# A change to a kernel

A Trainium2 kernel in raw Bass. Each change is traced through the code before it is run; then its result is given, and at the end why.

## The inputs

From the reference program:

~~~python
kernel_name = 'mk_gps_d1_gnn_r8_93bc4c'
~~~

The reference program's inputs, by name, type and shape:

~~~text
x: float32 [6250, 256]
src: int32 [106250]
dst: int32 [106250]
edge_weight: float32 [106250]
edge_weight_n2: float32 [106250]
L0_gnn_weight_low: float32 [256, 256]
L0_gnn_weight_high: float32 [256, 256]
L0_gnn_weight_mlp: float32 [256, 256]
L0_gnn_att_vec_low: float32 [256, 1]
L0_gnn_att_vec_high: float32 [256, 1]
L0_gnn_att_vec_mlp: float32 [256, 1]
L0_gnn_att_vec: float32 [3, 3]
L0_mix_w_qkv: float32 [256, 768]
L0_mix_b_qkv: float32 [768]
L0_mix_kln_g: float32 [32]
L0_mix_kln_b: float32 [32]
L0_mix_vln_g: float32 [32]
L0_mix_vln_b: float32 [32]
L0_mix_w1: float32 [256, 256]
L0_mix_b1: float32 [256]
L0_mix_w2: float32 [256, 256]
L0_mix_b2: float32 [256]
L0_ffn_attention_mask: float32 [8, 1, 1, 512]
L0_ffn_wr: float32 [256, 1]
L0_ffn_br: float32 [1]
L0_ffn_w1: float32 [256, 1024]
L0_ffn_b1: float32 [1024]
L0_ffn_w2: float32 [1024, 256]
L0_ffn_b2: float32 [256]
~~~

## The kernel

This version passes the check below. Parts that the changes do not touch are left out, as marked.

~~~python
from contextlib import ExitStack
import concourse.bass as bass
from concourse import mybir
F32 = mybir.dt.float32
F16 = mybir.dt.float16
I32 = mybir.dt.int32
U16 = mybir.dt.uint16
BF16 = mybir.dt.bfloat16
ALU = mybir.AluOpType
ACT = mybir.ActivationFunctionType
AX = mybir.AxisListType
P = 128
BK = 64
HALF = 16
H1, H2 = 13, 8
HG = 6
BB = 30
GS = 10
GROUPS = BB // GS
# ... lines 20 to 26 stand in the diff
    return bass.ds(start, size)
def wait(eng, sem, value):
    if isinstance(value, int) and value <= 0:
        return
    eng.wait_ge(sem, value)
def build(nc, a, out):
    N, D = a["x"].shape
    E = a["src"].shape[0]
    HID = a["L0_ffn_w1"].shape[1]
    T = -(-N // P)
    TAIL = N - (T - 1) * P
    NB = 2 * T
    KD = D // P
    KF = HID // P
    HEADS, HC = 8, 32
# ... lines 42 to 45 left out
    G = -(-E // (P * BB))
# ... lines 47 to 50 left out
    UNITS = GC // 2
    STEPS = PR * UNITS
    CAP = 2 * STEPS
# ... lines 54 to 63 stand in the diff
    NW = 26
    FOUR = 4
    NQ = -(-T // FOUR)
    MIX = NQ + 1
    SPILL = 2
# ... lines 69 to 75 stand in the diff
        sems = {}
        def S(name):
            if name not in sems:
                sems[name] = ctx.enter_context(nc.semaphore(name))
# ... lines 80 to 86 stand in the diff
            for m in shape[1:]:
                n *= m
            width = n if dt in (F32, I32) else -(-n // 2)
            assert at + width <= AW, (at, shape)
            flat = arena_a[0:shape[0], at:at + width]
            if dt != F32:
                flat = flat.bitcast(dt)
# ... lines 94 to 97 left out
        class Region:
            def __init__(self, at):
                self.at = at
            def take(self, shape, dt=F32):
                t = place_at(self.at, shape, dt)
                n = 1
                for m in shape[1:]:
                    n *= m
                self.at += n if dt in (F32, I32) else -(-n // 2)
                return t
        base = sb("base", [P, T * D])
        side = sb("side", [P, T * D])
        spare = T * D - GS * P
        r1 = Region(0)
        raw = r1.take([P, 4, SLOTS])
        bkt = r1.take([P, SLOTS], BF16)
        MIXED = r1.at
# ... lines 115 to 130 left out
        diag = r1.take([P, NB])
        rankf = r1.take([P, GROUPS * NB], F16)
        stage_rec = r1.take([P, 2, GC * 4])
# ... lines 134 to 139 stand in the diff
        wlow = r2.take([P, KD, D])
        whigh = r2.take([P, KD, D])
        att_rows = r2.take([P, 2, D])
# ... lines 143 to 149 stand in the diff
        keyf = r2.take([P, 4, T])
        cand = r2.take([P, 15])
        cnt = r2.take([P, 15])
        thr = r2.take([P, 2, 5])
        mask = r2.take([P, T])
        assert r2.at <= SORTED
# ... lines 156 to 162 stand in the diff
        lg_prod = r2.take([P, 2, D])
        fh = r2.take([P, KF, P])
        lead = {"base": 0, "side": 0}
        def lead_take(where, shape, dt=F32):
            n = 1
            for m in shape[1:]:
                n *= m
            width = n if dt in (F32, I32) else -(-n // 2)
            at = lead[where]
            lead[where] = at + width
            assert lead[where] <= spare
            flat = (base if where == "base" else side)[0:shape[0], at:at + width]
            if dt != F32:
                flat = flat.bitcast(dt)
            if len(shape) == 2:
                return flat
            names = "abcd"[:len(shape) - 1]
            return flat.rearrange(f"p ({' '.join(names)}) -> p {' '.join(names)}", **dict(zip(names, shape[1:])))
# ... lines 181 to 202 left out
        ddi = lead_take("base", [P, G], I32)
        dlo = lead_take("base", [P, G], I32)
# ... lines 205 to 211 stand in the diff
        bqkv = lead_take("side", [P, 3 * D])
        wkv = lead_take("side", [P, KD, 2 * D])
        wq = lead_take("side", [P, KD, D])
# ... lines 215 to 218 left out
        free = ht[:, :, :, :, :].rearrange("p a k u n -> p (a k u n)")
        rest = free[:, 0:2 * D]
        part = free[:, 2 * D:3 * D].bitcast(BF16)
# ... lines 222 to 228 left out
        atm = lead_take("base", [P, KD, D])
# ... lines 230 to 286 stand in the diff
        const_1_5 = sb("const_1_5", [P, 1])
# ... lines 288 to 293 left out
        bank = [ctx.enter_context(nc.psum_tensor(f"bank{i}", [P, 512], F32)) for i in range(8)]
# ... lines 295 to 311 left out
        def parity(a, par):
            return a % 2 if isinstance(a, int) else par
        def tiles_of(a):
# ... lines 315 to 343 stand in the diff
            return v.rearrange("(t p) d -> p t d", p=P)
# ... lines 345 to 348 left out
        def _(sp):
            sp.wait_ge(S("raw_padded"), 3)
            for k, name in ((0, "src"), (3, "dst"), (1, "edge_weight"), (2, "edge_weight_n2")):
# ... lines 352 to 354 left out
                with nc.allow_non_contiguous_dma(reason="the few edges beyond whole columns"):
                    sp.dma_start(dst[:, 0:FULL], v[0:FULL * P].rearrange("(p t) -> p t", p=P)).then_inc(sem, 16)
                    sp.dma_start(dst[0:REST, FULL:FULL + 1], v[FULL * P:E].rearrange("(p t) -> p t", t=1)).then_inc(sem, 16)
            sp.dma_start(wqkv[:, :, :], a["L0_mix_w_qkv"].rearrange("(k p) n -> p k n", p=P)).then_inc(S("qkv_loaded"), 16)
            sp.dma_start(bqkv[:, :], a["L0_mix_b_qkv"].rearrange("(o n) -> o n", o=1).to_broadcast([P, 3 * D])).then_inc(S("qkv_loaded"), 16)
            def load_x(a, par):
                wait(sp, S("xn_ready"), a - 1)
                sp.sem_inc(S("sp_tick"), 1)
# ... lines 363 to 367 left out
            def store_xn(a):
                sp.wait_ge(S("xn_ready"), a + 1)
                sp.sem_inc(S("sp_tick"), 1)
                if tiles_of(a) == 1:
                    sp.dma_start(tail_rows(xn_dram), xs[0:TAIL, 0, :]).then_inc(S("xn_stored"), 16)
                else:
                    sp.dma_start(quad_rows(xn_dram, a), xs[:, :, :]).then_inc(S("xn_stored"), 16)
            load_x(0, 0)
            sp.dma_start(b2m, a["L0_mix_b2"].rearrange("(o n) -> o n", o=1).to_broadcast([P, D])).then_inc(S("b2_loaded"), 16)
            sp.dma_start(b2f, a["L0_ffn_b2"].rearrange("(o n) -> o n", o=1).to_broadcast([P, D])).then_inc(S("b2_loaded"), 16)
            load_x(1, 1)
            cols = dict(reason="biases by partition")
            sp.dma_start(att_mlp[:, :], a["L0_gnn_att_vec_mlp"].rearrange("d o -> o d").to_broadcast([P, D])).then_inc(S("w_loaded"), 16)
            sp.dma_start(br[:, :], a["L0_ffn_br"].rearrange("(o n) -> o n", o=1).to_broadcast([P, 1])).then_inc(S("w_loaded"), 16)
# ... lines 382 to 403 left out
            def load_mix(a, par):
                wait(sp, S("l3_ready"), a - 1)
                sp.sem_inc(S("sp_tick"), 1)
                one = tiles_of(a) == 1
# ... lines 408 to 411 left out
                wait(sp, S("mix_sum"), a)
                sp.sem_inc(S("sp_tick"), 1)
                wait(sp, S("mxt_done"), 2 * a)
                sp.sem_inc(S("sp_tick"), 1)
                if one:
                    sp.dma_start(xs[0:TAIL, 0, :], tail_rows(xn_dram)).then_inc(S("mix_loaded"), 16)
                else:
                    sp.dma_start(xs[:, :, :], quad_rows(xn_dram, a)).then_inc(S("mix_loaded"), 16)
# ... lines 420 to 425 left out
            for k, name in enumerate(("L0_gnn_att_vec_low", "L0_gnn_att_vec_high")):
                sp.dma_start(att_rows[:, k, :], a[name].rearrange("d o -> o d").to_broadcast([P, D])).then_inc(S("rows_loaded"), 16)
# ... lines 428 to 457 stand in the diff
                sp.dma_start(out[t0 * P:full * P, :].rearrange("(t p) d -> p t d", p=P),
# ... lines 459 to 462 left out
        def _(pool):
            def const(ins):
                ins.then_inc(S("const"), 1)
            pool.memset(raw[:, 0, :].bitcast(I32)[:, FULL:SLOTS], NB * BK).then_inc(S("raw_padded"), 1)
            pool.memset(raw[:, 3, :].bitcast(I32)[:, FULL:SLOTS], 0).then_inc(S("raw_padded"), 1)
# ... lines 468 to 495 left out
            def piece(ins):
# ... lines 497 to 515 left out
            def scatter(g, par):
                pool.wait_ge(S("rec_staged"), g + 1)
                pool.sem_inc(S("pool_tick"), 1)
                pool.wait_ge(S("idx_ready"), g + 1)
                pool.sem_inc(S("pool_tick"), 1)
                for u in range(UNITS):
                    pool.indirect_dma_start(
                        rec_dram, bass.IndirectOffsetOnAxis(ap=idx[0:PR, par, u:u + 1], axis=0),
                        stage_rec[0:PR, par, u * 8:(u + 1) * 8], None).then_inc(S(f"scattered{par}"), 16)
# ... lines 525 to 546 stand in the diff
        @block.vector
        def _(dve):
            chain = [0]
            def step(ins, do_wait=True):
                chain[0] += 1
                ins.then_inc(S("dve_step"), 1)
                if do_wait:
                    dve.wait_ge(S("dve_step"), chain[0])
# ... lines 555 to 562 left out
            for half in range(2):
                c0, n = half * SLOTS // 2, SLOTS // 2 // HG
                for k, (o, w) in enumerate(((oh1, H1), (oh2, H2))):
                    ov = o.rearrange("p (g h j) -> p g h j", h=w, j=HG)[:, half * n:(half + 1) * n]
                    for v in range(w):
                        dve.tensor_scalar(ov[:, :, v, :], h12[:, k, c0:c0 + n * HG].rearrange("p (g j) -> p g j", j=HG), float(v), None,
                                          ALU.is_equal).then_inc(S("digits_ready"), 1)
# ... lines 570 to 578 left out
            step(dve.tensor_scalar(neg98[:, :], ident[:, NB:NB + 1], -1.0, None, ALU.mult), False)
            step(dve.tensor_copy(bkt[:, :], digit[:, 0, :]), False)
# ... lines 581 to 587 stand in the diff
            prod4 = prod[:, :, :].rearrange("p (s j) b -> p s j b", s=GROUPS)
            same4 = same[:, :, :].rearrange("p (s j) k -> p s j k", s=GROUPS)
# ... lines 590 to 596 left out
            def find_ties(g):
                b = bkt3[:, ds(g * GROUPS, GROUPS), :]
                dve.tensor_tensor(same4, b.unsqueeze(3).to_broadcast([P, GROUPS, GS, GS]),
                                  b.unsqueeze(2).to_broadcast([P, GROUPS, GS, GS]), ALU.is_equal).then_inc(S("same_set"), 1)
# ... lines 601 to 608 left out
            def place(g, par):
# ... lines 610 to 612 left out
                with nc.allow_low_precision(reason="whole numbers below 2 ** 13, one of a bucket's and at most nine ties"):
                    dve.tensor_tensor(prod[:, :, 0:H], prod[:, :, 0:H], prod[:, :, H:2 * H], ALU.add).then_inc(S("prod_half"), 1)
                    dve.wait_ge(S("prod_half"), g + 1)
                    dve.tensor_reduce(posi[:, :], prod[:, :, 0:H], AX.X, ALU.add).then_inc(S("pos_set"), 1)
                dve.wait_ge(S("pos_set"), g + 1)
                dve.tensor_scalar(gci[:, :], posi[:, :], GC - 1, None, ALU.bitwise_and).then_inc(S("cell_set"), 1)
# ... lines 619 to 621 left out
                if isinstance(g, int) and g == G - 1:
                    step(dve.tensor_tensor(p32[:, par, :], posi[:, :], gci[:, :], ALU.subtract))
                    dve.tensor_tensor(p32[:, par, :], p32[:, par, :], pad_off[:, :], ALU.add).then_inc(S("pos_ready"), 1)
# ... lines 625 to 698 left out
            def mix_out(a, par):
# ... lines 700 to 709 left out
                dve.tensor_tensor(xl[:, par, 0:m, :], side[:, ds(FOUR * a * D, m * D)].rearrange("p (t d) -> p t d", d=D),
                                  att_mlp[:, :].unsqueeze(1).to_broadcast([P, m, D]), ALU.mult).then_inc(S("l3_prod"), 1)
                dve.wait_ge(S("l3_prod"), a + 1)
                dve.tensor_reduce(l3[:, ds(FOUR * a, m)], xl[:, par, 0:m, :], AX.X, ALU.add).then_inc(S("l3_ready"), 1)
            def slot(g, par, kv, ln, post, mix, mixed):
                more = not isinstance(g, int) or g + 1 < G
                first = isinstance(g, int) and g == 0
# ... lines 717 to 732 left out
                if is_batch(g):
                    cells(g)
# ... lines 735 to 740 stand in the diff
                    ln_moments(ln, 1 - par)
# ... lines 742 to 795 left out
            def fold_w1():
                dve.wait_ge(S("w1p_done"), 1)
# ... lines 798 to 803 stand in the diff
                    wv = wqkv[:, k, :].rearrange("p (h s c) -> p h s c", h=HEADS, s=3)[:, :, 1:3, :]
                    mk = wmean[:, k * 16:(k + 1) * 16].rearrange("p (h s) -> p h s", s=2)
                    step(dve.tensor_reduce(mk, wv, AX.X, ALU.add))
# ... lines 807 to 812 left out
                dve.sem_inc(S("wkv_ready"), 1)
# ... lines 814 to 821 left out
            dve.tensor_reduce(hcnt[0:M, :, :].rearrange("p b k -> p (b k)"), hsel[0:M, :, :], AX.X, ALU.add).then_inc(S("hist_split"), 1)
# ... lines 823 to 831 left out
            dve.tensor_scalar(diag[0:NB, :], ident[0:NB, 0:NB], lpo[0:NB, 0:1], None, ALU.mult).then_inc(S("diag_ready"), 1)
# ... lines 833 to 836 left out
            dve.tensor_tensor_scan(incl[0:NR, :], runs_all[0:NR, :], ones_f[0:NR, 0:G], 0.0, ALU.add, ALU.mult).then_inc(S("totals_ready"), 1)
# ... lines 838 to 856 left out
            dve.sem_inc(S("bkv_ready"), 1)
# ... lines 858 to 860 left out
            dve.scalar_tensor_tensor(delta[0:NR, :], excl[0:NR, :], gstart[0:NR, 0:1], lposs[0:NR, :],
                                     ALU.add, ALU.subtract).then_inc(S("delta_ready"), 1)
            step(dve.tensor_copy(pclip[:, :], bank[6][0:1, 128:128 + NR]))
# ... lines 864 to 905 stand in the diff
                    ins.then_inc(S("pa"), 1)
                    dve.wait_ge(S("pa"), n0 + k)
                if isinstance(i, int) and i == 0:
# ... lines 909 to 919 left out
                dve.tensor_reduce(sg[:, 5, 0:1], sg[:, 3, :], AX.X, ALU.min).then_inc(S("att_in"), 1)
# ... lines 921 to 933 left out
                dve.sem_inc(S("dve_tick"), 1)
# ... lines 935 to 938 left out
                dve.tensor_scalar(nri[:, 1:2], nri[:, 0:1], -1.0, float(0x5F3759DF), ALU.mult, ALU.add).then_inc(S("x1_guess"), 1)
            def post_b(i):
                dve.wait_ge(S("x1_rs"), i + 1)
                wait(dve, S("xt_psum"), i)
                dve.tensor_scalar(x2n[:, :], x1[:, :], mv[:, 0:1], nr[:, 4:5], ALU.subtract, ALU.mult).then_inc(S("x2_ready"), 1)
# ... lines 944 to 948 left out
                dve.tensor_scalar(wall[:, ds(i, 1)], nr[:, 5:6], br[:, 0:1], None, ALU.add).then_inc(S("w_ready"), 1)
                dve.wait_ge(S("w_ready"), i + 1)
# ... lines 951 to 968 stand in the diff
            step(dve.tensor_copy(wkey[:, 0:T - 1], wall[:, 0:T - 1]))
            dve.wait_ge(S("w_masked"), 1)
            wb = wkey[:, :].bitcast(I32)
# ... lines 972 to 980 left out
            for part in range(2):
                key = keyf[:, 0 if part == 0 else 2, :]
                for r in range(4):
# ... lines 984 to 987 left out
                    dve.tensor_reduce(cnt[:, :], cmpb[:, :, :], AX.X, ALU.add).then_inc(S("cnt_ready"), 1)
# ... lines 989 to 1027 left out
        def _(act):
            def quotients(g, s, par):
# ... lines 1030 to 1036 left out
                flat = quot.rearrange("p j q -> p (j q)")
# ... lines 1038 to 1086 left out
            def slot(g, par, kv, ln, post, mix, mixed):
                more = not isinstance(g, int) or g + 1 < G
                pairs = pairs_of(kv) if kv is not None else pairs_of(mix) if mix is not None else ()
                done, ready = ("xt_done", "xt_ready") if kv is not None else ("mxt_done", "mxt_ready")
# ... lines 1091 to 1128 left out
            def gelu(i, part):
                act.wait_ge(S("f1_psum"), 2 * i + part + 1)
                for f in range(part * KF // 2, (part + 1) * KF // 2):
# ... lines 1132 to 1138 stand in the diff
                    ins = act.activation(aggt[:, k, :, :].rearrange("p v (h n) -> p v h n", h=2),
                                         bank[2][:, k * D:(k + 1) * D].rearrange("p (h v n) -> p v h n", h=2, v=2), ACT.Copy)
                ins.then_inc(S("aggt_ready"), 1)
                act.wait_ge(S("lh_psum"), i)
                wait(act, S("lh_used"), i - 1)
# ... lines 1144 to 1165 left out
            def scale_y(a):
                act.wait_ge(S("y_psum"), a + 1)
                act.wait_ge(S("w_ready"), a + 1)
                act.activation(side[:, ds(a * D, D)], bank[7][:, 0:D], ACT.Copy, scale=wall[:, ds(a, 1)]).then_inc(S("y_ready"), 1)
            def stage(i, here, before1, before2, before3):
                if before1:
                    sums(i)
# ... lines 1173 to 1179 stand in the diff
                if not here:
                    scale_y(i - 3)
                    gelu(i - 2, 0)
                    newton(i)
                    gelu(i - 2, 1)
                    return
                if before1:
                    newton(i)
                if before3:
                    scale_y(i - 3)
                if before2:
                    gelu(i - 2, 0)
                    gelu(i - 2, 1)
# ... lines 1193 to 1206 left out
        def _(pe):
            def mm(out_, lhsT, rhs, start, stop, **kw):
                return pe.matmul(out_, lhsT, rhs, start=start, stop=stop, **kw)
            def ranks(g):
                pe.wait_ge(S("oh_ready"), g + 1)
                wait(pe, S("idx_ready"), g - 1)
# ... lines 1213 to 1225 left out
            for g in range(G):
                if g % (G // 2) == 0:
                    pe.wait_ge(S("digits_ready"), (H1 + H2) * (1 + g // (G // 2)))
# ... lines 1229 to 1239 left out
            mm(bank[6][0:NR, 32:32 + G], before_f[0:NR, 0:NR], runs[0:NR, :], True, True).then_inc(S("lpos_ready"), 1)
            pe.wait_ge(S("diag_ready"), 1)
            ranks(0)
            pe.wait_ge(S("totals_ready"), 1)
            mm(bank[6][0:NR, 64:65], before_f[0:NR, 0:NR], incl[0:NR, G - 1:G], True, True)
# ... lines 1245 to 1250 stand in the diff
                sv = steps[:, :].rearrange("p (u q) -> p u q", u=UNITS)
                dg = dig[:, :, :].rearrange("p g c -> p (g c)")
# ... lines 1253 to 1255 left out
            def permute(g, s, par):
                pe.wait_ge(S("quot_ready"), GROUPS * g + s + 1)
                pe.wait_ge(S("cellrec_ready"), GROUPS * g + s + 1)
                if s == 0:
                    wait(pe, S("rec_staged"), g)
                moved = bank[1][:, par * P:(par + 1) * P]
                for j in range(GS):
                    ins = mm(moved, quots[s][:, j, :], cellrec[:, s * GS + j, :], s == 0 and j == 0, s == GROUPS - 1 and j == GS - 1,
                             skip_group_check=True)
# ... lines 1265 to 1269 left out
            def transposes(a, pr, n, done, ready):
                wait(pe, S(ready), 2 * a + pr)
# ... lines 1272 to 1274 left out
                ins.then_inc(S(done), 1)
            def kv_product(a, t):
                pr, u = t // 2, t % 2
                pe.wait_ge(S("xt_ready"), 2 * a + pr + 1)
                wait(pe, S("kn_ready"), FOUR * a - FOUR + t + 1)
                wait(pe, S("v_copied"), FOUR * a - FOUR + t + 1)
# ... lines 1281 to 1285 left out
            def add_kv(a, t, n=P):
                pe.wait_ge(S("kn_ready"), FOUR * a + t + 1)
                pe.wait_ge(S("v_copied"), FOUR * a + t + 1)
# ... lines 1289 to 1342 left out
            def slot(g, par, kv, ln, post, mix, mixed):
                more = not isinstance(g, int) or g + 1 < G
# ... lines 1345 to 1390 left out
                if more and not (isinstance(g, int) and g == 0):
                    ranks(g + 1)
# ... lines 1393 to 1409 stand in the diff
                        ins = mm(bank[4 + part][:, (f % 4) * P:(f % 4 + 1) * P], w1f[:, k, f * P:(f + 1) * P], x2t[:, k, :],
                                 k == 0, k == KD - 1)
                return ins
            def down(lo, hi):
                for f in range(lo, hi):
# ... lines 1415 to 1422 stand in the diff
                        for h in range(2):
                            ins = pe.transpose(bank[2][:, k * D + h * P:k * D + (h + 1) * P], agg[:, h, k * P:(k + 1) * P], ident[:, :])
                    ins.then_inc(S("at_psum"), 1)
                if before3:
                    wait(pe, S("y_ready"), i - 3)
                    mm(bank[7][:, 0:D], ones_b[0:65, :], b2f3[0:65, :], True, False)
                    pe.wait_ge(S("fh_ready"), (i - 2) * KF)
                if before2:
                    pe.wait_ge(S("x2_ready"), i - 1)
                    for k in range(KD):
                        ins = pe.transpose(bank[6][:, k * P:(k + 1) * P], x2n[:, k * P:(k + 1) * P], ident[:, :])
                    ins.then_inc(S("xt_psum"), 1)
                if before1:
                    if isinstance(i, int) and i == 1:
                        pe.wait_ge(S("ffn_loaded"), 16 * 4)
                    pe.wait_ge(S("aggt_ready"), i)
                    wait(pe, S("lh_ready"), i - 1)
                    for v, w in enumerate((wlow, whigh)):
                        for k in range(KD):
                            ins = mm(bank[3][:, v * D:(v + 1) * D], aggt[:, k, v, :], w[:, k, :], k == 0, k == KD - 1)
# ... lines 1443 to 1449 stand in the diff
                    pe.wait_ge(S("x2t_ready"), i - 1)
                    for part in range(2):
# ... lines 1452 to 1459 stand in the diff
            def down_bias(a):
                wait(pe, S("y_ready"), a)
# ... lines 1462 to 1487 left out
            mm(bank[0][:, 200:201], ones_f[:, :], kc[:, 1:2], True, True).then_inc(S("eq_done"), 1)
# ... lines 1489 to 1508 left out
~~~

## The check

Each version is built for the chip and then run in the instruction-level simulator with its race detector on. The run must end, and the outputs must be finite and agree with the reference within bounds. A version can fail by a data race, a semaphore race, a deadlock, NaN or inf, wrong values, a read of memory that it has not written, or a refusal by the build. The simulator fills memory that was never written with NaN and refuses most reads of bytes that still belong to an earlier tile.

## Change 1, to the kernel above

~~~diff
--- before.py
+++ after.py
@@ -20,7 +20,8 @@
 GC = 32
 OFF = 2016
 GR = 32
-RR = 64
+VIS = 5
+NBUF = 4
 EPS = 1e-5
 SENTINEL = -3.0e38
 def ds(start, size):
@@ -54,10 +55,11 @@
     CHUNKS = G * STEPS
     NT = NB + 1
     NR = H1 * H2
-    COLS = 2 * -(-(E + NB * G) // (2 * P))
-    CBITS = (COLS - 1).bit_length()
-    SEL = 12
+    COLS = 4 * -(-(E + NB * G) // (4 * P))
+    CBITS = COLS.bit_length()
+    BOTH = 2 * VIS
     NG = -(-COLS // HALF)
+    QUADS = COLS // 4
     SCAT = 16 * UNITS
     KEEP = max(1, int(0.5 * N)) - 1
     Q = T // 2
@@ -69,7 +71,7 @@
     OUT = ((0, 4), (4, 10), (10, 18), (18, 26), (26, 34), (34, 42), (42, 49))
     assert D == 256 and HID == 1024 and T == 49 and NB < NT <= NR and G % 2 == 0 and G == 28
     assert BB * P + NB <= PR * GC and T == FOUR * (NQ - 1) + 1 and G == 2 * MIX and BB * P + NB - OFF <= 2048 and OFF % GC == 0 and BB % HG == 0 and FULL < SLOTS
-    assert CHUNKS * 2 < 2 ** 17 and 3 * CBITS < 31 and GR > 4 and NG * HALF * P // 2 <= CHUNKS and (COLS - GR) % 2 == 0 and (NB * BK) // (BK * H2) < H1
+    assert CHUNKS * 2 < 2 ** 17 and 2 * CBITS <= 24 and GR == 32 and BOTH == 10 and 8 * P >= COLS and NG * HALF >= COLS + BOTH and NG * HALF * P // 2 <= CHUNKS and COLS % 4 == 0 and (NB * BK) // (BK * H2) < H1
     xn_dram = nc.dram_tensor("xn_rows", (N, D), F32).ap()
     rec_dram = nc.dram_tensor("sorted_records", (CHUNKS, 8), F32).ap()
     with ExitStack() as ctx:
@@ -80,7 +82,7 @@
             return sems[name]
         def sb(name, shape, dt=F32):
             return ctx.enter_context(nc.sbuf_tensor(name, shape, dt))
-        AW = 24300
+        AW = 26000
         arena_a = sb("arena", [P, AW])
         def place_at(at, shape, dt=F32):
             n = 1
@@ -134,6 +136,33 @@
         quots = [base[:, spare:T * D].rearrange("p (j q) -> p j q", q=P), side[:, spare:T * D].rearrange("p (j q) -> p j q", q=P),
                  r1.take([P, GS, P])]
         iota_q = r1.take([P, STEPS], U16)
+        iota32 = r1.take([P, P])
+        earlier = r1.take([P, GS, GS], BF16)
+        before_f = r1.take([P, P])
+        qiota = r1.take([P, UNITS], I32)
+        lpo = r1.take([P, G])
+        lq = r1.take([P, G])
+        dig = r1.take([P, G, 2], BF16)
+        same = r1.take([P, BB, GS], BF16)
+        posi = r1.take([P, BB], I32)
+        gci = r1.take([P, BB], I32)
+        p32 = r1.take([P, 2, BB])
+        dtmp = r1.take([P, UNITS])
+        idx = r1.take([P, 2, UNITS], I32)
+        wmean = r1.take([P, 2 * KD * HEADS])
+        bmean = r1.take([P, 2 * HEADS])
+        att_mlp = r1.take([P, D])
+        st4 = r1.take([P, FOUR, 6])
+        mv4 = r1.take([P, FOUR, 2])
+        sd4 = r1.take([P, 2, FOUR])
+        kvs = r1.take([P, 3, FOUR, 2 * HEADS])
+        rvs = r1.take([P, FOUR, 2 * HEADS])
+        rkv = r1.take([P, FOUR, HEADS])
+        off = r1.take([P, GC])
+        pad_off = r1.take([P, BB])
+        r2 = Region(0)
+        rring = r2.take([P, NG * HALF, 4])
+        assert r2.at <= MIXED
         r2 = Region(MIXED)
         w1f = r2.take([P, KD, HID])
         w2f = r2.take([P, KF, D])
@@ -143,7 +172,6 @@
         wr = r2.take([P, D])
         x1 = r2.take([P, D])
         x2n = r2.take([P, D])
-        rring = r2.take([P, RR, 4])
         x2t = r2.take([P, KD, P])
         wkey = r2.take([P, T])
         keyi = r2.take([P, 4, T], I32)
@@ -156,7 +184,10 @@
         r2 = Region(SORTED)
         cmpb = place_at(SORTED, [P, 15, T])
         gring = r2.take([P, GR, D])
-        msel = r2.take([P, SEL, P])
+        msel = r2.take([P, NBUF, VIS, P])
+        here = r2.take([P, NBUF, VIS, BK], BF16)
+        msel_x = r2.take([P, P])
+        here_x = r2.take([P, BK])
         agg = r2.take([P, 2, D])
         aggt = r2.take([P, KD, 2, P])
         lh = r2.take([P, 2 * D])
@@ -205,7 +236,15 @@
         pclip = lead_take("side", [1, NR])
         pint = lead_take("side", [1, NR], I32)
         ptab = lead_take("side", [1, NR], I32)
-        pparts = lead_take("side", [1, 3, T], I32)
+        pcol = r1.take([1, NB + 1])
+        starts = r1.take([1, 2, NB])
+        span = r1.take([1, NB])
+        over = r1.take([1, NB])
+        over_sum = r1.take([1, NB])
+        words = r1.take([1, NB])
+        far = r1.take([P, 2, NB])
+        past = r1.take([P, 2, NB])
+        last = r1.take([P, 6])
         halfdiff = lead_take("side", [P, P])
         off_i = lead_take("side", [P, GC], I32)
         wqkv = lead_take("side", [P, KD, 3 * D])
@@ -230,57 +269,33 @@
         ident = sb("ident", [P, P])
         ones_f = sb("ones_f", [P, P])
         ones_b = sb("ones_b", [P, P], BF16)
-        earlier = sb("earlier", [P, GS, GS], BF16)
         before = sb("before", [P, P], BF16)
-        before_f = sb("before_f", [P, P])
         zero_b = sb("zero_b", [P, KVW], BF16)
         iota_b = sb("iota_b", [P, NR], BF16)
         iota15 = sb("iota15", [P, 15])
         ramp = sb("ramp", [P, NR], I32)
-        iota32 = sb("iota32", [P, P])
-        qiota = sb("qiota", [P, UNITS], I32)
-        nbase = sb("nbase", [P, NB])
         io64 = sb("io64", [P, BK])
-        lpo = sb("lpo", [P, G])
-        lq = sb("lq", [P, G])
-        dig = sb("dig", [P, G, 2], BF16)
-        same = sb("same", [P, BB, GS], BF16)
-        posi = sb("posi", [P, BB], I32)
-        gci = sb("gci", [P, BB], I32)
-        p32 = sb("p32", [P, 2, BB])
-        dtmp = sb("dtmp", [P, UNITS])
-        idx = sb("idx", [P, 2, UNITS], I32)
-        packed = sb("packed", [1, T], I32)
-        wmean = sb("wmean", [P, 2 * KD * HEADS])
-        bmean = sb("bmean", [P, 2 * HEADS])
+        packed = sb("packed", [1, NB], I32)
+        more_at = sb("more_at", [1, NB], I32)
+        free_word = sb("free_word", [P, 1], I32)
         bq = sb("bq", [P, KD])
         gam_v = sb("gam_v", [P, HC])
         bet_v = sb("bet_v", [P, HC])
         gam_k = sb("gam_k", [P, 1])
         bet_k = sb("bet_k", [P, 1])
         b1m = sb("b1m", [P, KD])
-        att_mlp = sb("att_mlp", [P, D])
         att9 = sb("att9", [P, 9])
         br = sb("br", [P, 1])
         b1f = sb("b1f", [P, KF])
         b2f3 = sb("b2f3", [P, D], BF16)
         st6 = sb("st6", [P, 6])
         mv = sb("mv", [P, 2])
-        st4 = sb("st4", [P, FOUR, 6])
-        mv4 = sb("mv4", [P, FOUR, 2])
-        sd4 = sb("sd4", [P, 2, FOUR])
         kv_sum = sb("kv_sum", [P, 2 * KD])
         kv_row = sb("kv_row", [P, 2 * KD])
-        kvs = sb("kvs", [P, 3, FOUR, 2 * HEADS])
-        rvs = sb("rvs", [P, FOUR, 2 * HEADS])
-        rkv = sb("rkv", [P, FOUR, HEADS])
-        off = sb("off", [P, GC])
-        pad_off = sb("pad_off", [P, BB])
         bp = sb("bp", [P, KD])
         b1p = sb("b1p", [P, KD])
         lg = sb("lg", [P, 3])
         l3 = sb("l3", [P, T])
-        here_nodes = sb("here_nodes", [P, 2, BK])
         sg = sb("sg", [P, 8, 3])
         nr = sb("nr", [P, 8])
         nri = sb("nri", [P, 2], I32)
@@ -315,29 +330,17 @@
             return 1 if isinstance(a, int) and a == NQ - 1 else FOUR
         def pairs_of(a):
             return ((0, 1),) if tiles_of(a) == 1 else ((0, 2), (1, 2))
-        def col_ranges(eng, i):
-            v = eng.value_load(packed[0:1, ds(i, 1)], min_val=0, max_val=2 ** (3 * CBITS) - 1)
-            one = 2 ** CBITS
-            return [eng.snap(e, min_val=0, max_val=COLS - 1) for e in (v % one, (v // one) % one, v // (one * one))]
-        def bucket_cols(eng, lo, hi, side, body):
-            body(lo, 1, 8 + 2 * side, True)
-            more = eng.snap(hi - lo, min_val=0, max_val=COLS - 1)
-            fours = eng.snap(more // 4, min_val=0, max_val=COLS // 4)
-            with eng.If(fours > 0):
-                with eng.Fori(0, fours) as t:
-                    body(lo + 4 * t + 1, 2, 4 * side, False)
-                    body(lo + 4 * t + 3, 2, 4 * side + 2, False)
-            with eng.If(more % 4 > 1):
-                body(lo + (more & (2 ** CBITS - 4)) + 1, 2, 4 * side, False)
-            with eng.If(more % 2 > 0):
-                body(hi, 1, 9 + 2 * side, False)
+        def bucket_word(eng, b):
+            return eng.value_load(packed[0:1, b:b + 1], min_val=0, max_val=2 ** (2 * CBITS) - 1)
+        def first_col(eng, word):
+            return eng.snap(word % 2 ** CBITS, min_val=0, max_val=COLS - 1)
+        def extra_cols(eng, word):
+            return eng.snap((word // 2 ** CBITS) % 2 ** CBITS, min_val=0, max_val=COLS - 1)
+        def extras_so_far(eng, b):
+            return eng.value_load(more_at[0:1, b:b + 1], min_val=0, max_val=COLS - 1)
         def pipeline(eng, stage, end):
-            stage(0, True, False, False, False)
-            stage(1, True, True, False, False)
-            stage(2, True, True, True, False)
-            with eng.Fori(3, T) as i:
-                stage(i, True, True, True, True)
-            stage(T, False, True, True, True)
+            for i in range(T + 1):
+                stage(i, i < T, i > 0, i > 1, i > 2)
             end()
         def quad_rows(dram, a):
             v = dram[ds(a * FOUR * P, FOUR * P), :] if not isinstance(a, int) else dram[a * FOUR * P:(a + 1) * FOUR * P, :]
@@ -428,30 +431,37 @@
             sp.dma_start(wr[:, :], a["L0_ffn_wr"].rearrange("d o -> o d").to_broadcast([P, D])).then_inc(S("rows_loaded"), 16)
             for par in range(2):
                 sp.wait_ge(S(f"scattered{par}"), SCAT * (G // 2))
-            def load_records(group, ring):
+            def load_records(piece):
                 flat = rec_dram.rearrange("c (h f) -> (c h) f", f=4)
-                src = flat[ds(group * (P * HALF), P * HALF), :] if not isinstance(group, int) else flat[group * P * HALF:(group + 1) * P * HALF, :]
+                src = flat[piece * P * HALF:(piece + 1) * P * HALF, :]
                 with nc.allow_non_contiguous_dma(reason="one record to a partition"):
-                    sp.dma_start(rring[:, ring * HALF:(ring + 1) * HALF, :], src.rearrange("(t p) f -> p t f", p=P)).then_inc(S(f"records{ring}"), 16)
-            for r in range(4):
-                load_records(r, r)
-            def relay(kk, u, columns=GR):
-                k = 2 * kk + u
-                for j in range(columns // 2):
-                    sp.wait_ge(S(f"gathered{j}"), 32 * k + 32)
-                    sp.sem_inc(S("g_ready"), 2)
-                    if j == GR // 4 - 1 and not (isinstance(k, int) and k == 0):
-                        sp.wait_ge(S("col_free"), GR * k + 4)
-                        for v in range(2):
-                            if not (isinstance(k, int) and 2 * k + 2 + v >= NG):
-                                load_records(2 * k + 2 + v, 2 * (1 - u) + v)
-            relay(0, 0)
-            relay(0, 1)
-            with sp.Fori(1, COLS // RR) as kk:
-                relay(kk, 0)
-                relay(kk, 1)
-            for u in range(-(-(COLS % RR) // GR)):
-                relay(COLS // RR, u, min(GR, COLS % RR - u * GR))
+                    sp.dma_start(rring[:, piece * HALF:(piece + 1) * HALF, :],
+                                 src.rearrange("(t p) f -> p t f", p=P)).then_inc(S(f"records{piece % 4}"), 16)
+            def records_in(piece):
+                sp.wait_ge(S(f"records{piece % 4}"), 16 * (piece // 4) + 16)
+                sp.sem_inc(S("rec_ready"), HALF)
+            sp.wait_ge(S("frees_known"), 1)
+            for piece in range(4):
+                load_records(piece)
+            records_in(0)
+            for q in range(QUADS):
+                sp.wait_ge(S(f"gathered{q % (GR // 4)}"), 64 * (q // (GR // 4)) + 64)
+                sp.sem_inc(S("g_ready"), 4 if q + 1 < QUADS else 4 + BOTH)
+                if q % 2 == 1 and 4 * q + 12 < COLS:
+                    group = (q + 1) // 2 + 1
+                    if group >= GR // 8:
+                        word = sp.value_load(free_word[group:group + 1, 0:1], min_val=1, max_val=2 ** 19 - 1)
+                        used = sp.snap(word % 256, min_val=1, max_val=255)
+                        used_x = sp.snap(word // 256, min_val=1, max_val=2 ** 11 - 1)
+                        sp.wait_ge(S("sel_used"), used)
+                        sp.sem_inc(S("sp_tick"), 1)
+                        sp.wait_ge(S("sel_x_used"), used_x)
+                        sp.sem_inc(S("col_free"), 8)
+                if q % 4 == 0:
+                    if q // 4 + 1 < NG:
+                        records_in(q // 4 + 1)
+                    if q // 4 + 4 < NG:
+                        load_records(q // 4 + 4)
             for n, (t0, t1) in enumerate(OUT):
                 sp.wait_ge(S("out_ready"), n + 1)
                 full = min(t1, T - 1)
@@ -525,22 +535,16 @@
             for g in range(G):
                 scatter(g, g % 2)
             pool.wait_ge(S("xn_stored"), 16 * NQ)
-            def gather(kk, columns=RR):
-                for v in range(columns):
-                    if v % HALF == 0:
-                        pool.wait_ge(S(f"records{v // HALF}"), 16 * kk + 16)
-                        pool.sem_inc(S("pool_tick"), 1)
-                    free = RR * kk + v + 1 - GR + 4
-                    if v % 2 == 0 and not (isinstance(free, int) and free <= 0):
-                        pool.wait_ge(S("col_free"), free)
-                        pool.sem_inc(S("pool_tick"), 1)
-                    pool.indirect_dma_start(
-                        gring[:, v % GR, :], None, xn_dram,
-                        bass.IndirectOffsetOnAxis(ap=rring[:, v, 3:4].bitcast(I32), axis=0)).then_inc(S(f"gathered{v % GR // 2}"), 16)
-            gather(0)
-            with pool.Fori(1, COLS // RR) as kk:
-                gather(kk)
-            gather(COLS // RR, COLS % RR)
+            for c in range(COLS):
+                if c % HALF == 0:
+                    pool.wait_ge(S(f"records{c // HALF % 4}"), 16 * (c // HALF // 4) + 16)
+                    pool.sem_inc(S("pool_tick"), 1)
+                if c % 8 == 0 and c >= GR:
+                    pool.wait_ge(S("col_free"), c + 8 - GR)
+                    pool.sem_inc(S("pool_tick"), 1)
+                pool.indirect_dma_start(
+                    gring[:, c % GR, :], None, xn_dram,
+                    bass.IndirectOffsetOnAxis(ap=rring[:, c, 3:4].bitcast(I32), axis=0)).then_inc(S(f"gathered{c % GR // 4}"), 16)
             pool.wait_ge(S("w_ready"), T)
             pool.affine_select(out=wkey[:, T - 1:T], in_=wall[:, T - 1:T], compare_op=ALU.is_ge, fill=SENTINEL,
                                base=TAIL - 1, pattern=[[0, 1]], channel_multiplier=-1).then_inc(S("w_masked"), 1)
@@ -581,7 +585,6 @@
             step(dve.tensor_copy(iota32[:, :], row32[:, :]), False)
             step(dve.tensor_tensor(earlier[:, :, :], iota_b[:, 0:GS].unsqueeze(2).to_broadcast([P, GS, GS]),
                                    iota_b[:, 0:GS].unsqueeze(1).to_broadcast([P, GS, GS]), ALU.is_gt), False)
-            step(dve.tensor_scalar(nbase[:, :], ramp[:, 0:NB], float(BK), None, ALU.mult), False)
             step(dve.tensor_copy(io64[:, :], ramp[:, 0:BK]), False)
             step(dve.tensor_copy(off[:, :], off_i[:, :]))
             bkt3 = bkt[:, :].rearrange("p (u j) -> p u j", j=GS)
@@ -735,6 +738,8 @@
                     cell_records(g)
                 if first:
                     wkv_weights()
+                if isinstance(g, int) and g == 1:
+                    free_words()
                 if fold:
                     fold_q()
                 if ln is not None:
@@ -798,6 +803,23 @@
                 step(dve.tensor_copy(w1p[:, :, :].rearrange("p j c -> p (j c)"), bank[6][:, :]), False)
                 step(dve.tensor_tensor(b1p[:, :], bank[3][:, 8:8 + KD], b1m[:, :], ALU.add))
                 dve.memset(nr[:, 0:1], 0.0).then_inc(S("w1p_ready"), 1)
+            def free_words():
+                step(dve.tensor_copy(last[:, 0:1], qiota[:, 0:1]))
+                step(dve.tensor_scalar(last[:, 0:1], last[:, 0:1], 8.0 / UNITS, float(7 - GR), ALU.mult, ALU.add))
+                step(dve.tensor_scalar(past[:, :, :], far[:, :, :], last[:, 0:1], None, ALU.is_le))
+                step(dve.tensor_tensor(far[:, 1, :], far[:, 1, :], far[:, 0, :], ALU.subtract))
+                step(dve.tensor_scalar(last[:, 1:2], last[:, 0:1], float(1 - VIS), None, ALU.add))
+                step(dve.tensor_reduce(last[:, 2:4], past[:, :, :], AX.X, ALU.add))
+                step(dve.tensor_scalar(far[:, 0, :], far[:, 0, :], -1.0, last[:, 1:2], ALU.mult, ALU.add))
+                step(dve.tensor_scalar(far[:, 1, :], far[:, 1, :], float(-VIS), None, ALU.add))
+                step(dve.scalar_tensor_tensor(far[:, 0, :], far[:, 0, :], 0.0, far[:, 1, :], ALU.max, ALU.min))
+                step(dve.tensor_reduce(last[:, 4:5], far[:, 0, :], AX.X, ALU.add))
+                step(dve.tensor_tensor(last[:, 5:6], last[:, 3:4], last[:, 2:3], ALU.is_ge))
+                step(dve.scalar_tensor_tensor(last[:, 5:6], last[:, 2:3], 2.0, last[:, 5:6], ALU.mult, ALU.add))
+                step(dve.tensor_scalar(last[:, 4:5], last[:, 4:5], 256.0, 255.0, ALU.mult, ALU.add))
+                step(dve.tensor_tensor(last[:, 4:5], last[:, 4:5], last[:, 5:6], ALU.add))
+                step(dve.tensor_copy(free_word[:, :], last[:, 4:5]))
+                dve.sem_inc(S("frees_known"), 1)
             def wkv_weights():
                 dve.wait_ge(S("qkv_loaded"), 32)
                 for k in range(KD):
@@ -864,42 +886,61 @@
             step(dve.memset(pclip[:, NB:NR], float(COLS * P - 1)))
             step(dve.tensor_copy(pint[:, :], pclip[:, :]))
             step(dve.tensor_scalar(ptab[:, :], pint[:, :], 7, None, ALU.logical_shift_right))
-            for k in range(3):
-                part = ptab[:, k:k + 2 * T].rearrange("p (t u) -> p t u", u=2)[:, :, 0]
-                step(dve.tensor_scalar(pparts[:, k, :], part, CBITS * k, None, ALU.logical_shift_left))
-            step(dve.tensor_tensor(packed[:, :], pparts[:, 0, :], pparts[:, 1, :], ALU.bitwise_or))
-            dve.tensor_tensor(packed[:, :], packed[:, :], pparts[:, 2, :], ALU.bitwise_or).then_inc(S("ptab_ready"), 1)
+            step(dve.tensor_copy(pcol[:, :], ptab[:, 0:NB + 1]))
+            step(dve.tensor_tensor(span[:, :], pcol[:, 1:NB + 1], pcol[:, 0:NB], ALU.subtract))
+            step(dve.tensor_scalar(over[:, :], span[:, :], float(1 - BOTH), 0.0, ALU.add, ALU.max))
+            step(dve.tensor_tensor_scan(over_sum[:, :], over[:, :], ones_f[0:1, 0:NB], 0.0, ALU.add, ALU.mult), False)
+            step(dve.scalar_tensor_tensor(words[:, :], over[:, :], float(2 ** CBITS), pcol[:, 0:NB], ALU.mult, ALU.add), False)
+            step(dve.tensor_copy(starts[:, 0, :], pcol[:, 0:NB]), False)
+            step(dve.scalar_tensor_tensor(starts[:, 1, :], pcol[:, 0:NB], float(VIS), over[:, :], ALU.add, ALU.add))
+            step(dve.tensor_tensor(over_sum[:, :], over_sum[:, :], over[:, :], ALU.subtract))
+            step(dve.tensor_copy(more_at[:, :], over_sum[:, :]), False)
+            dve.tensor_copy(packed[:, :], words[:, :]).then_inc(S("ptab_ready"), 1)
             dve.wait_ge(S("diff_ready"), 1)
+            dve.wait_ge(S("starts_spread"), 1)
             step(dve.tensor_copy(ddi[0:NR, :], bank[7][0:NR, 0:G]))
             step(dve.tensor_scalar(dlo[0:NR, :], ddi[0:NR, :], 255, None, ALU.bitwise_and))
             step(dve.tensor_tensor(dig[0:NR, :, 0], ddi[0:NR, :], dlo[0:NR, :], ALU.subtract), False)
             step(dve.tensor_copy(dig[0:NR, :, 1], dlo[0:NR, :]))
+            step(dve.tensor_copy(far[:, :, :], bank[7][:, P:P + 2 * NB].rearrange("p (s b) -> p s b", s=2)))
             dve.wait_ge(S("const"), 18)
             schedule(dve, slot)
             dve.wait_ge(S("ptab_ready"), 1)
-            def select(b, col, n, at_slot, first):
-                it = dve.snap(col + b)
-                gathered = dve.snap(col + n)
-                at = dve.snap((col % RR) * 4)
-                flat = rring[:, :, :].rearrange("p s f -> p (s f)")
-                free = dve.snap(it + 2 if first else it + 1)
-                dve.wait_ge(S("g_ready"), gathered)
-                dve.wait_ge(S("sel_used"), free)
-                for j in range(n):
-                    a_j = at if j == 0 else dve.snap(((col + j) % RR) * 4)
-                    dve.scalar_tensor_tensor(msel[:, at_slot + j, :].rearrange("p (v n) -> p v n", v=2), here_nodes[:, :, :],
-                                             flat[:, ds(a_j, 1)],
-                                             flat[:, ds(a_j + 1, 2)].unsqueeze(2).to_broadcast([P, 2, BK]),
-                                             ALU.is_equal, ALU.mult).then_inc(S("sel_ready"), 1)
-                if not first:
-                    dve.sem_inc(S("col_free"), n)
-            def bucket(b, lo, hi, side_of):
-                if not (isinstance(b, int) and b == 0):
-                    dve.wait_ge(S("sel_ready"), lo + b + 1)
-                dve.tensor_scalar(here_nodes[:, :, :], io64[:, :].unsqueeze(1).to_broadcast([P, 2, BK]), nbase[:, ds(b, 1)], None,
-                                  ALU.add).then_inc(S("nodes_set"), 1)
-                dve.wait_ge(S("nodes_set"), b + 1)
-                bucket_cols(dve, lo, hi, side_of, lambda col, n, slot, first: select(b, col, n, slot, first))
+            fields = arena_a[:, :]
+            def hot(out_, b, at, n):
+                r = fields[:, ds(at, 4 * n)].rearrange("p (c f) -> p c f", f=4)
+                return dve.scalar_tensor_tensor(out_, io64[:, :].unsqueeze(1).to_broadcast([P, n, BK]), float(BK * b),
+                                                r[:, :, 0:1].to_broadcast([P, n, BK]), ALU.add, ALU.is_equal)
+            def weigh(out_, hots, at, n):
+                r = fields[:, ds(at, 4 * n)].rearrange("p (c f) -> p c f", f=4)
+                return dve.tensor_tensor(out_, hots.unsqueeze(2).to_broadcast([P, n, 2, BK]),
+                                         r[:, :, 1:3].unsqueeze(3).to_broadcast([P, n, 2, BK]), ALU.mult)
+            def select(b, visit, at):
+                buf = visit % NBUF
+                hot(here[:, buf, :, :], b, at, VIS).then_inc(S("here_set"), 1)
+                dve.wait_ge(S("here_set"), visit + 1)
+                weigh(msel[:, buf, :, :].rearrange("p c (v n) -> p c v n", v=2), here[:, buf, :, :], at, VIS).then_inc(S("sel_ready"), 1)
+            def extras(b, lo, more):
+                with dve.If(more > 0):
+                    done = extras_so_far(dve, b)
+                    with dve.Fori(0, more) as e:
+                        at = dve.snap((lo + e + VIS) * 4, min_val=0, max_val=(COLS - 1) * 4)
+                        dve.wait_ge(S("rec_ready"), dve.snap(lo + e + VIS + 1))
+                        dve.wait_ge(S("sel_x_used"), dve.snap(done + e + 1))
+                        hot(here_x[:, :].unsqueeze(1), b, at, 1).then_inc(S("here_x_set"), 1)
+                        dve.wait_ge(S("here_x_set"), dve.snap(done + e + 1))
+                        weigh(msel_x[:, :].rearrange("p (c v n) -> p c v n", c=1, v=2), here_x[:, :].unsqueeze(1), at, 1).then_inc(S("sel_x_ready"), 1)
+            def bucket(b):
+                word = bucket_word(dve, b)
+                lo = first_col(dve, word)
+                more = extra_cols(dve, word)
+                dve.wait_ge(S("rec_ready"), dve.snap(lo + VIS))
+                wait(dve, S("sel_used"), 2 * b + 1 - NBUF)
+                select(b, 2 * b, dve.snap(lo * 4, min_val=0, max_val=(COLS - 1) * 4))
+                extras(b, lo, more)
+                dve.wait_ge(S("rec_ready"), dve.snap(lo + more + BOTH))
+                wait(dve, S("sel_used"), 2 * b + 2 - NBUF)
+                select(b, 2 * b + 1, dve.snap((lo + more + VIS) * 4, min_val=0, max_val=(COLS - 1 + VIS) * 4))
             def post_a(i):
                 n0 = 13 * i
                 def nxt(ins, k):
@@ -951,18 +992,16 @@
             def stage(i, here, before1, before2, before3):
                 if here:
                     dve.sem_inc(S("dve_tick"), 1)
-                    lo, mid, hi = col_ranges(dve, i)
                 if before2:
                     post_b(i - 2)
                 if here:
-                    bucket(2 * i, lo, mid, 0)
+                    bucket(2 * i)
                 if before1:
                     post_a(i - 1)
                 if here:
-                    bucket(2 * i + 1, mid, hi, 1)
+                    bucket(2 * i + 1)
             step(dve.tensor_scalar(att_neg[:, :, :], att9[:, :].rearrange("p (a b) -> p b a", a=3), -1.0 / 12.0, None, ALU.mult))
             step(dve.memset(const_1_5[:, :], 1.5))
-            dve.sem_inc(S("sel_ready"), 1)
             def end():
                 post_b(T - 1)
             pipeline(dve, stage, end)
@@ -1132,7 +1171,7 @@
                     act.activation(fh[:, f, :], bank[4 + part][:, (f % 4) * P:(f % 4 + 1) * P], ACT.Gelu_apprx_tanh,
                                    bias=b1f[:, f:f + 1]).then_inc(S("fh_ready"), 1)
             def sums(i):
-                act.wait_ge(S("acc_b"), i)
+                act.wait_ge(S("sel_used"), 4 * i)
                 act.activation(agg[:, 1, :], bank[1][:, 0:D], ACT.Copy).then_inc(S("agg_b"), 1)
                 act.wait_ge(S("at_psum"), i)
                 for k in range(KD):
@@ -1173,7 +1212,7 @@
                 if before2:
                     copy_x2t(i - 2)
                 if here:
-                    act.wait_ge(S("acc_a"), i + 1)
+                    act.wait_ge(S("sel_used"), 4 * i + 2)
                     act.activation(agg[:, 0, :], bank[0][:, 0:D], ACT.Copy).then_inc(S("agg_a"), 1)
                 if before1:
                     attention(i)
@@ -1245,6 +1284,8 @@
             mm(bank[6][0:1, 128:128 + NR], incl[0:NR, G - 1:G], before_f[0:NR, 0:NR], True, True).then_inc(S("gstart_ready"), 1)
             pe.wait_ge(S("delta_ready"), 1)
             mm(bank[7][0:NR, 0:G], halfdiff[0:NR, 0:NR], delta[0:NR, :], True, True).then_inc(S("diff_ready"), 1)
+            pe.wait_ge(S("ptab_ready"), 1)
+            mm(bank[7][:, P:P + 2 * NB], ones_f[0:1, :], starts[0:1, :, :].rearrange("o s b -> o (s b)"), True, True).then_inc(S("starts_spread"), 1)
             def chunk_dests(g):
                 pe.wait_ge(S("steps_set"), g + 1)
                 pe.wait_ge(S("rank_copied"), G if isinstance(g, int) and g == G - 1 else g + 2)
@@ -1393,17 +1434,31 @@
             schedule(pe, slot)
             pe.wait_ge(S("ptab_ready"), 1)
             pe.wait_ge(S("rec_staged"), G)
-            def sum_cols(b, col, n, at_slot, first, acc):
-                ready = pe.snap(col + b + 1)
-                gathered = [pe.snap(((col + j) % GR) * D) for j in range(n)]
-                rows = gring[:, :, :].rearrange("p s d -> p (s d)")
-                for j in range(n):
-                    pe.wait_ge(S("sel_ready"), ready + j + 1)
-                    mm(acc[:, 0:D], msel[:, at_slot + j, :], rows[:, ds(gathered[j], D)], first and j == 0, False,
-                       skip_group_check=True).then_inc(S("sel_used"), 1)
-            def bucket(b, lo, hi, side_of, acc, done):
-                bucket_cols(pe, lo, hi, side_of, lambda col, n, slot, first: sum_cols(b, col, n, slot, first, acc))
-                mm(acc[:, 0:1], zero_b[:, 0:P], zero_b[:, 0:1], False, True, skip_group_check=True).then_inc(S(done), 1)
+            rows = gring[:, :, :].rearrange("p s d -> p (s d)")
+            def add_col(acc, weights, col, start, stop):
+                at = pe.snap((col % GR) * D)
+                return mm(acc[:, 0:D], weights, rows[:, ds(at, D)], start, stop, skip_group_check=True)
+            def bucket(b, acc):
+                word = bucket_word(pe, b)
+                lo = first_col(pe, word)
+                more = extra_cols(pe, word)
+                pe.wait_ge(S("g_ready"), pe.snap(lo + VIS))
+                pe.wait_ge(S("sel_ready"), 2 * b + 1)
+                for j in range(VIS):
+                    ins = add_col(acc, msel[:, 2 * b % NBUF, j, :], lo + j, j == 0, False)
+                ins.then_inc(S("sel_used"), 1)
+                with pe.If(more > 0):
+                    done = extras_so_far(pe, b)
+                    with pe.Fori(0, more) as e:
+                        pe.wait_ge(S("g_ready"), pe.snap(lo + e + VIS + 1))
+                        pe.wait_ge(S("sel_x_ready"), pe.snap(done + e + 1))
+                        add_col(acc, msel_x[:, :], lo + e + VIS, False, False).then_inc(S("sel_x_used"), 1)
+                rest = pe.snap(lo + more)
+                pe.wait_ge(S("g_ready"), pe.snap(rest + BOTH))
+                pe.wait_ge(S("sel_ready"), 2 * b + 2)
+                for j in range(VIS):
+                    ins = add_col(acc, msel[:, (2 * b + 1) % NBUF, j, :], rest + VIS + j, False, j == VIS - 1)
+                ins.then_inc(S("sel_used"), 1)
             def up(part):
                 for f in range(part * KF // 2, (part + 1) * KF // 2):
                     for k in range(KD):
@@ -1415,8 +1470,6 @@
                     ins = mm(bank[7][:, 0:D], fh[:, f, :], w2f[:, f, :], False, f == KF - 1)
                 return ins
             def stage(i, here, before1, before2, before3):
-                if here:
-                    lo, mid, hi = col_ranges(pe, i)
                 if before1:
                     pe.wait_ge(S("agg_b"), i)
                     for k in range(KD):
@@ -1443,7 +1496,7 @@
                     ins.then_inc(S("lh_psum"), 1)
                 if here:
                     wait(pe, S("agg_a"), i)
-                    bucket(2 * i, lo, mid, 0, bank[0], "acc_a")
+                    bucket(2 * i, bank[0])
                 if before3:
                     down(0, KF).then_inc(S("y_psum"), 1)
                 if before2:
@@ -1452,8 +1505,8 @@
                         up(part).then_inc(S("f1_psum"), 1)
                 if here:
                     wait(pe, S("agg_b"), i)
-                    bucket(2 * i + 1, mid, hi, 1, bank[1], "acc_b")
-            pe.sem_inc(S("sel_used"), 3)
+                    bucket(2 * i + 1, bank[1])
+            pe.sem_inc(S("sel_x_used"), 1)
             def count_total(r):
                 pe.wait_ge(S("cnt_ready"), r + 1)
                 mm(bank[0][:, 0:15], ones_f[:, :], cnt[:, :], True, True).then_inc(S("cnt_total"), 1)
~~~

### Trace

1. Hunks in order.
 - Constants: RR goes, VIS=5 and NBUF=4 come. COLS becomes a multiple of 4, CBITS = COLS.bit_length(), BOTH=10, QUADS=COLS//4.
 - Arena: AW 24300 to 26000. Many single tiles, `att_mlp` among them, move into region r1. `rring` moves to arena offset 0 with NG*HALF columns. `msel`, `here`, `msel_x` and `here_x` follow `gring`.
 - `pcol`, `starts`, `over`, `far`, `past` and `last` are new r1 tiles. `packed`, `more_at` and `free_word` are sb tiles.
 - `pipeline` is unrolled.
 - SP: records by piece, `rec_ready`, `g_ready` by 4, `col_free` from `free_word`.
 - Pool: unrolled gather, four to a semaphore.
 - DVE: `free_words`, table code, `select`/`extras`/`bucket`.
 - ACT: waits on `sel_used` replace `acc_a`/`acc_b`.
 - PE: `starts_spread` into bank 7, five columns per visit into banks 0 and 1, one initial `sel_x_used`.

2. Column coverage. `over` = max(span-9, 0). Visit one takes lo..lo+4, the extras lo+5..lo+4+over, visit two lo+over+5..lo+over+9. For span 8: over 0, columns lo..lo+9, past hi. For span 12: over 3, columns lo..lo+12, exactly hi. The surplus columns are masked by `io64 + 64b == field`. Each visited column is summed once per bucket. Closed.

3. Columns beyond COLS. The highest column is max(lo+9, hi), at most COLS+8. The assertion `NG * HALF >= COLS + BOTH` covers `rring`. A zero mask times NaN would give NaN, so those records must be finite. The scatter sends every one of PR*UNITS chunks in each of G batches, CHUNKS chunks in all, and `NG*HALF*P//2 <= CHUNKS`. Destination formation is left out; its NB+1 buckets and disjoint writes suggest that every chunk is filled. The `gring` slots read there hold columns 32 earlier, already gathered. The last `g_ready` increment is 4+10, for a total of COLS+10, and the largest wait is hi+1 or lo+10. Reached.

4. `free_words`. For group n, `last` = 8n-25; n=4 gives 7, the last of columns 0..7. With k first visits and m second visits starting at or before `last`, the code forms 256x + 255 + 2k + (m>=k). This equals 256(x+1) + 2k-1+(m>=k). Required use is max(2k-1, 2m) with m<=k, so the low byte is right, at most 196. For extras, clamp(last-lo-4, 0, over) is exactly how many lie at or before `last`. The +1 matches `pe.sem_inc(S("sel_x_used"), 1)`. `past` is taken before `far` is rewritten, and each step waits. The scaled `qiota` assumes its first column is p*UNITS; its fill is left out.

5. Ring release. Group n is handled after q=2n-3, so q=5 for columns 32..39. The 24 columns announced must allow the visits starting at or before 7. The largest need is last+10=17, also for an intervening second visit. For a middle group 50: q=97, 392 columns announced, last=375, need 385. Sum of increments is 8(n-3)=8n-24, and Pool waits c+8-32, the same. The condition `4*q+12 < COLS` is 8n < COLS, exactly the groups that exist. No hang.

6. DMA semaphores. Do two laps share `gathered0` unsafely? SP waits 64 at q=0; the second lap needs `col_free` 8, raised after q=5. Do `records0` increments for piece 4 run ahead of Pool's wait? Piece 4 starts after `gathered0` reached 64, when Pool had passed c=0. Piece 5 starts at q=4, after column 16 was gathered, so Pool had passed its wait for piece 1. Ordered.

7. Selection buffers. Visit v waits `sel_used` at v-3, so visit v-4 has finished. The increment sits on the fifth matmul, and the Trainium skill's TensorE page says matmuls complete in program order. `hot` to `weigh` has the `here_set` wait. Extra number done+e waits `sel_x_used` >= done+e+1, which with the initial one means the previous extra was used; `more_at` is the exclusive sum of `over`. Closed.

8. Accumulators. Bucket 2i ends at `sel_used` 4i+2, which ACT awaits before reading bank 0. Bucket 2i-1 ends at 4i, awaited in `sums(i)`. PE waits `agg_a` i and `agg_b` i before restarting the banks. Could DVE stall in extras while PE needs `post_a(i-1)`? PE needs `agg_b`, `aggt_ready` and `x2_ready` before bucket 2i, and the last comes from `post_b(i-2)`, earlier on DVE. No printed cycle.

9. Bank 7. `starts_spread` writes columns 128..323 with start; the PSUM page of the Trainium skill says this clears bits, not data, so 0..27 survive. DVE waits for both matmuls before it reads the bank. PE waits `ptab_ready`, raised before DVE's wait. Neither a collision nor a hang.

10. Aliasing. `rring` on `raw` and `bkt`: with SLOTS=G*BB=840, MIXED is 3360+420=3780, and a `rring` of some 54 pieces takes 3456. SP loads it after every scatter. The moved r1 tiles appear to lie under tiles that the second r2 takes, since it starts at SORTED. Is `att_mlp` still read by `mix_out(12)` in the final slot when those tiles are first written? The printed waits on the gather path include the scatters, `frees_known`, `xn_stored` and records; none printed names `l3_ready` 13. The slot body and schedule are left out, so an order through the last batch can be neither shown nor excluded. This stays the chief risk. The other moved tiles serve sorting and folding, before the scatters.

11. Space and code. Moved tiles free about 5.7 KB, `here_nodes`, `nbase` and old `packed` about 1.1 KB. The arena adds 6.8 KB and the new tables 0.8 KB. Net is near +0.8 KB; base and side take 100352 B and the arena 104000 B, leaving about 8.6 KB of some 208 KiB, against roughly 5 KB of printed tiles. The left-out tiles prevent a full sum. `free_words` needs slot 1 with an integer g, also in left-out lines.

12. Weighing. The column protocol, counts and buffer reuse close exactly. The riskiest access is the gather into `gring` over recycled r1 tiles, closed for sorting data by `sp.wait_ge(S(f"scattered{par}"), ...)`; less certain is the reuse of `att_mlp`. No printed line establishes a failure, so a pass is forecast, with a data race next.

Verdict before the run: it passes the check (chance of passing: 64 in 100).

### Result

The version passed the check. It also gave the right result on a Trainium2 chip.

## Why change 1 passed

A near version failed with a data race:

~~~text
PsumBankConflict: PSUM bank conflict (core 0): PE WRITE(bank7) and the earlier DVE READ(bank7) both use PSUM bank 7, partitions 0-31, and nothing orders them: the earlier instruction is DVE instruction #130 and engine PE is only synchronized with DVE instructions through #129.
Prior Instruction I-7236 : DVE TensorCopy wait:S[diff_ready]>=1 out=[dt.int32@base_set+9549:[[12544, 104], [1, 28]]] in=[dt.float32@bank7_set:[[512, 104], [1, 28]]]  update:S[dve_step]++1
[cut]
~~~

From that version to this one (the hunks that bear on the fault; one other is left out):

~~~diff
--- before.py
+++ after.py
@@ -898,9 +898,9 @@
             dve.tensor_copy(packed[:, :], words[:, :]).then_inc(S("ptab_ready"), 1)
             dve.wait_ge(S("diff_ready"), 1)
+            dve.wait_ge(S("starts_spread"), 1)
             step(dve.tensor_copy(ddi[0:NR, :], bank[7][0:NR, 0:G]))
             step(dve.tensor_scalar(dlo[0:NR, :], ddi[0:NR, :], 255, None, ALU.bitwise_and))
             step(dve.tensor_tensor(dig[0:NR, :, 0], ddi[0:NR, :], dlo[0:NR, :], ALU.subtract), False)
             step(dve.tensor_copy(dig[0:NR, :, 1], dlo[0:NR, :]))
-            dve.wait_ge(S("starts_spread"), 1)
             step(dve.tensor_copy(far[:, :, :], bank[7][:, P:P + 2 * NB].rearrange("p (s b) -> p s b", s=2)))
             dve.wait_ge(S("const"), 18)
~~~

The easiest place to break is bank 7. Before the schedule PE writes it twice: the `diff_ready` matmul fills columns 0 to 27 and the `starts_spread` matmul columns 128 to 323. DVE then reads both parts.

PE starts the second write after `ptab_ready`, which DVE raises before its first read of the bank. That wait therefore orders nothing against the read. In this version `dve.wait_ge(S("starts_spread"), 1)` stands before the `ddi` copy, so both writes are complete before DVE reads at all.

The near version had that wait only before the `far` copy. Its message names DVE I-7236, the copy from bank 7 into `ddi`, waiting only for `diff_ready`. It says PE was synchronized through DVE instruction #129, while the read is #130. The PE instruction is cut off; it is likely the `starts_spread` matmul.

Disjoint columns do not help. The PSUM page of the Trainium skill gives the rule: two engines in one bank and quadrant at once collide, whichever bytes they touch. The message applies the same rule.

Elsewhere, four selection buffers are guarded by `wait(dve, S("sel_used"), 2 * b + 1 - NBUF)` and `wait(dve, S("sel_used"), 2 * b + 2 - NBUF)`, and gathers by `col_free`, which SP raises only after both use counts.

The trace in hindsight. Step 9 decided it, with "DVE waits for both matmuls before it reads the bank"; step 12 nevertheless ranked the gather over recycled tiles as the riskiest access.

Step 10 is false in "The other moved tiles serve sorting and folding, before the scatters": `idx` moved too, and every scatter reads it through `ap=idx[0:PR, par, u:u+1]`. The `scattered0` and `scattered1` waits cover that read.

Step 10 also rested on left-out values: `SLOTS` and the place of `SORTED`. Step 3 rested on left-out destination code, and steps 4 and 11 on the `qiota` fill and the call in slot 1. The pass settles that the checker found no unordered access to `att_mlp`, no unwritten record and no lack of space; it does not show which left-out line orders them.

To carry over. When a second matmul is added to a PSUM bank and quadrant that another engine already reads, check that the reader's first access waits for the new matmul too, or that the matmul waits for the reads before it and the later reads wait for the matmul; disjoint columns are not enough.
